# A change to a kernel

A Trainium2 kernel in raw Bass. Each change is traced through the code before it is run; then its result is given, and at the end why.

## The inputs

The reference program's inputs, by name, type and shape:

~~~text
x: float32 [2500, 256]
src: int32 [40000]
dst: int32 [40000]
edge_attr_64: float32 [40000, 64]
edge_type_8: int32 [40000]
edge_weight: float32 [40000]
L0_gnn_basis: float32 [4, 256, 256]
L0_gnn_comp: float32 [8, 4]
L0_gnn_loop_weight: float32 [256, 256]
L0_gnn_bias_param: float32 [256]
L0_ffn_router_w1: float32 [256, 128]
L0_ffn_router_b1: float32 [128]
L0_ffn_router_w2: float32 [128, 6]
L0_ffn_router_b2: float32 [6]
L0_ffn_expert_w1: float32 [6, 256, 256]
L0_ffn_expert_b1: float32 [6, 256]
L0_ffn_expert_w2: float32 [6, 256, 256]
L0_ffn_expert_b2: float32 [6, 256]
L0_ffn_expert_w3: float32 [6, 256, 256]
L0_ffn_expert_b3: float32 [6, 256]
L1_gnn_Wq: float32 [256, 256]
L1_gnn_bq: float32 [256]
L1_gnn_Wk: float32 [256, 256]
L1_gnn_bk: float32 [256]
L1_gnn_Wv: float32 [256, 256]
L1_gnn_bv: float32 [256]
L1_gnn_We: float32 [64, 32]
L1_gnn_be: float32 [32]
L1_gnn_Wo: float32 [256, 256]
L1_gnn_bo: float32 [256]
L1_gnn_ln1_g: float32 [256]
L1_gnn_ln1_b: float32 [256]
L1_gnn_ln2_g: float32 [256]
L1_gnn_ln2_b: float32 [256]
L1_gnn_W1: float32 [256, 1024]
L1_gnn_b1: float32 [1024]
L1_gnn_W2: float32 [1024, 256]
L1_gnn_b2: float32 [256]
L1_gnn_alpha: float32 [1]
L1_gnn_beta: float32 [1]
L1_ffn_router_w: float32 [8, 256]
L1_ffn_w1: float32 [8, 256, 256]
L1_ffn_b1: float32 [8, 256]
L1_ffn_w2: float32 [8, 256, 256]
L1_ffn_b2: float32 [8, 256]
~~~

## The kernel

This version passes the check below. Parts that the changes do not touch are left out, as marked.

~~~python
from contextlib import ExitStack
import concourse.bass as bass
from concourse import mybir
P = 128
N = 2500
NT = -(-N // P)
NP = NT * P
BT = 4
BLK = BT * P
NB = NP // BLK
D = 256
DK = D // P
E = 40000
G = 8
ET = -(-E // (P * G)) * G
EP = ET * P
W = 32
XS = NP // W
KS = ET + XS
ACCW = NP + W
# ... lines 21 to 23 left out
E0 = 6
E1 = 8
H = 8
DH = D // H
ED = 64
FF = 4 * D
FK = FF // P
# ... lines 31 to 35 left out
I32 = mybir.dt.int32
# ... lines 37 to 50 left out
class Tally:
    def __init__(self, sem, i=0, per=0, base=0):
        self.sem, self.i, self.per, self.n, self.base = sem, i, per, 0, base
    def at(self, n):
        return self.i * self.per + (self.base + n)
    def mark(self, ins):
        ins.then_inc(self.sem, 1)
        self.n += 1
    def wait(self, eng):
        eng.wait_ge(self.sem, self.at(self.n))
    def close(self):
        assert self.n == self.per, (self.n, self.per)
def settle(eng):
    eng.nop(nofuse=True)
def ds(a, n):
    return bass.ds(a, n)
# ... lines 67 to 69 left out
    def sb(self, name, shape, dt=F32):
        return self.ctx.enter_context(self.nc.sbuf_tensor(f"{self.prefix}_{name}", list(shape), dt))
    def ps(self, name, shape, dt=F32):
        return self.ctx.enter_context(self.nc.psum_tensor(f"{self.prefix}_{name}", list(shape), dt))
    def sem(self, name):
        return self.ctx.enter_context(self.nc.semaphore(f"{self.prefix}_{name}"))
def stage_tables(nc, d, g):
    with ExitStack() as ctx:
# ... lines 78 to 103 left out
        shapes_ready = m.sem("shapes_ready")
        ch = m.sem("chain")
# ... lines 106 to 112 left out
        with nc.Block() as block:
# ... lines 114 to 132 left out
            def _(pool):
                kw = dict(allow_small_or_imprecise_dtypes=True)
                nc.gpsimd.iota(diag[:, :], [[-1, P]], base=0, channel_multiplier=1, **kw)
                nc.gpsimd.iota(g.iota[:, :], [[1, W]], base=0, channel_multiplier=0, **kw)
                nc.gpsimd.iota(g.iota3[:, :], [[1, W], [0, 3]], base=0, channel_multiplier=0, **kw)
                nc.gpsimd.iota(pidx[:, :], [[0, 1]], base=0, channel_multiplier=1, **kw)
# ... lines 139 to 145 stand in the diff
                nc.vector.memset(g.eps[:, :], EPS)
                nc.vector.memset(g.none[:, :], 0.0)
                nc.vector.memset(g.coef[:, :, :], 0.0)
                t.mark(nc.vector.memset(g.dstrel[:, ET:KS + G], -1.0))
                dve.wait_ge(shapes_ready, 1)
# ... lines 151 to 269 left out
def stage_self_loop(nc, d, g):
    with ExitStack() as ctx:
        m = Mem(nc, ctx, "self")
        nm = Norm(m, 0, 1)
        xn = m.sb("xn", [P, BT, D])
# ... lines 275 to 277 left out
        ch = m.sem("chain")
        xn_ready = m.sem("xn_ready")
        turned = m.sem("turned")
        xnT_ready = m.sem("xnT_ready")
        y_ready = m.sem("y_ready")
        stored = m.sem("stored")
# ... lines 284 to 294 stand in the diff
                    xb = g.x[:, ds(i * BT, BT), :]
                    r = g.rows[:, ROW["bias0"][0]:ROW["bias0"][1]].unsqueeze(1).to_broadcast([P, BT, D])
                    t.mark(nc.vector.tensor_tensor(xb, psY[:, :, :], xb, ALU.add))
# ... lines 298 to 303 stand in the diff
                    norm_act(nc, act, g, nm, i, 1, 0)
                    act.wait_ge(turned, i + 1)
                    nc.scalar.copy(xnT[:, :, :], psT[:, :, :]).then_inc(xnT_ready, 1)
# ... lines 307 to 318 left out
            def _(sp):
                with sp.Fori(0, NB) as i:
                    sp.wait_ge(xn_ready, i + 1)
                    sp.dma_start(d.xn[ds(i * BLK, BLK), :].rearrange("(t p) c -> p t c", p=P), xn[:, :, :]).then_inc(stored, 16)
# ... lines 323 to 331 stand in the diff
        pool.wait_ge(free, i * (G // per) + (b // per + 1))
        settle(pool)
        nc.gpsimd.indirect_dma_start(ring[:, b, :], None, table[:, :],
                                     bass.IndirectOffsetOnAxis(ap=ixs[:, b:b + 1], axis=0)).then_inc(got[b], 16)
def free_at_first(nc, g, out, sem, n):
    nc.tensor.transpose(out, g.ident[0:32, 0:32], g.ident[0:32, 0:32]).then_inc(sem, n)
# ... lines 338 to 344 left out
def stage_gather0(nc, d, g):
    with ExitStack() as ctx:
        m = Mem(nc, ctx, "ga0")
        ixs = m.sb("ixs", [P, G], I32)
        xg = m.sb("xg", [P, G, D])
        oh = m.sb("oh", [P, 2, 4, W])
        M = m.sb("M", [P, 2, 4, NBASE, W])
        psZ = m.ps("psZ", [P, 4, 512])
        got = [m.sem(f"got{b}") for b in range(G)]
        copied = m.sem("copied")
# ... lines 355 to 357 left out
        z_added = m.sem("z_added")
        cleared = m.sem("cleared")
# ... lines 360 to 365 stand in the diff
                edge_loops(nc, pool, g, lambda i: gathers(nc, pool, g, xg, ixs, d.xn, got, copied, z_ready, 1, i))
            @block.vector
            def _(dve):
                nc.vector.memset(oh[:, 0, 0, :], 0.0).then_inc(z_added, 4)
                nc.vector.memset(g.ZT[:, :, :, :], 0.0).then_inc(cleared, 1)
                dve.wait_ge(cleared, 1)
                def build(i, h):
                    dve.wait_ge(z_ready, i * G + 4 * (h + 1))
                    at = ds(i * G + 4 * h, 4)
                    nc.vector.tensor_tensor(oh[:, h, :, :], g.iota[:, :].unsqueeze(1).to_broadcast([P, 4, W]),
                                            g.dstrel[:, at].unsqueeze(2).to_broadcast([P, 4, W]),
# ... lines 377 to 411 left out
def stage_bases(nc, d, g):
    with ExitStack() as ctx:
        m = Mem(nc, ctx, "bas")
        aT = m.sb("aT", [P, DK, BLK])
# ... lines 416 to 419 left out
        turned = m.sem("turned")
        added = m.sem("added")
        with nc.Block() as block:
            @block.tensor
            def _(pe):
                free_at_first(nc, g, psA[0:32, 0, 0:32], turned, 1)
                with pe.Fori(0, NB) as i:
                    pe.wait_ge(turned, i + 1)
                    for o in range(DK):
                        for b in range(NBASE):
                            for k in range(DK):
                                ins = nc.tensor.matmul(psA[:, o, :], g.basis[:, b, k, o * P:(o + 1) * P],
                                                       g.ZT[:, k, b, ds(i * BLK, BLK)],
# ... lines 433 to 439 stand in the diff
                    ins.then_inc(turned, 1)
            @block.scalar
            def _(act):
                with act.Fori(0, NB) as i:
                    for o in range(DK):
                        act.wait_ge(sums_ready, i * 2 + (o + 1))
                        act.wait_ge(turned, i + 1)
# ... lines 447 to 452 stand in the diff
                    nc.vector.tensor_tensor(xb, psB[:, :, :], xb, ALU.add).then_inc(added, 1)
# ... lines 454 to 502 left out
def vec(g, name, k=0):
    c = COL[name][0] + k
# ... lines 505 to 511 stand in the diff
    with ExitStack() as ctx:
# ... lines 513 to 515 left out
        xn = m.sb("xn", [P, BT, D])
# ... lines 517 to 520 left out
        acc = m.sb("acc", [P, BT, D])
        qkv = m.sb("qkv", [P, BT, 3 * D])
        q3 = m.sb("q3", [P, BT, 3, D], BF16)
        rest = m.sb("rest", [P, BT, D])
# ... lines 525 to 532 left out
        (s.chain, s.xn_ready, s.turned, s.xT_ready, s.hidden, s.rhT_ready, s.logits, s.gate_ready, s.gate_turned,
         s.gateT_ready, s.bias_mixed, s.acc_ready, s.a_ready, s.h1_ready, s.b_ready, s.h2_ready, s.c_ready, s.c_used,
         s.qkv_made, s.qkv_ready, s.part_made, s.rest_made, s.q3_ready, s.stored) = (m.sem(n) for n in names)
        with nc.Block() as block:
# ... lines 537 to 545 stand in the diff
                    gates_dve(nc, dve, g, r, t, i, E0, psW[:, 1, 0:BT * E0].rearrange("p (t e) -> p t e", t=BT), row(g, "rb2"), 2)
# ... lines 547 to 557 left out
                    for e in range(E0):
                        for q in range(BT):
                            if q % 2 == 0:
                                dve.wait_ge(s.c_ready, i * (E0 * BT) + (e * BT + q + 2))
                            dve.wait_ge(s.c_used, i * (E0 * BT) + (e * BT + q + 1))
                            nc.vector.scalar_tensor_tensor(out=acc[:, q, :], in0=psC[:, q, :], scalar=r.gate[:, q, e:e + 1],
                                                           in1=acc[:, q, :], op0=ALU.mult, op1=ALU.add).then_inc(s.c_used, 1)
                    dve.wait_ge(s.c_used, i * (E0 * BT) + (E0 * BT + BT))
                    xb = g.x[:, ds(i * BT, BT), :]
                    t.mark(nc.vector.tensor_tensor(xb, xb, acc[:, :, :], ALU.add))
# ... lines 568 to 574 stand in the diff
                        nc.vector.tensor_tensor(qkv[:, q, :], R[:, 0:3 * D], row(g, "qkvb"), ALU.add).then_inc(s.qkv_ready, 1)
                    dve.wait_ge(s.part_made, i * 2 + 1)
                    nc.vector.tensor_tensor(rest[:, :, :], qkv[:, :, 0:D], q3[:, :, 0, :], ALU.subtract).then_inc(s.rest_made, 1)
                    dve.wait_ge(s.part_made, i * 2 + 2)
                    nc.vector.tensor_tensor(q3[:, :, 2, :], rest[:, :, :], q3[:, :, 1, :], ALU.subtract).then_inc(s.q3_ready, 1)
                    t.close()
            @block.scalar
            def _(act):
                with act.Fori(0, NB) as i:
# ... lines 584 to 588 left out
                    for n, (what, e) in enumerate(order):
                        if what == "C":
                            continue
                        for o in range(DK):
                            src, ready, h, done, b = (psA, s.a_ready, h1, s.h1_ready, "eb1") if what == "A" else \
# ... lines 594 to 601 left out
                        if (what, e) == ("B", 1):
                            act.wait_ge(s.gate_turned, i + 1)
                            nc.scalar.copy(r.gateT[:, :], psC[0:E0, 0:2, :].rearrange("p a c -> p (a c)")).then_inc(s.gateT_ready, 1)
                            act.wait_ge(s.bias_mixed, i + 1)
                            nc.scalar.copy(acc[:, :, :], psW[:, :, :].rearrange("p a c -> p (a c)").rearrange("p (t c) -> p t c", t=BT)).then_inc(s.acc_ready, 1)
                    norm_act(nc, act, g, nm, i, 3, 1)
                    norm_act(nc, act, g, nm, i, 3, 2)
                    act.wait_ge(s.turned, i * 2 + 2)
                    for k in range(DK):
# ... lines 611 to 624 stand in the diff
                    pe.wait_ge(s.xT_ready, i * 2 + 1)
# ... lines 626 to 635 stand in the diff
                                                           start=(k == 0), stop=(k == DK - 1))
# ... lines 637 to 643 stand in the diff
                                                           start=(k == 0), stop=(k == DK - 1))
                                ins.then_inc(s.b_ready, 1)
                        if what == "C":
                            pe.wait_ge(s.h2_ready, i * (2 * E0) + (2 * e + 2))
                            for q in range(BT):
                                if q % 2 == 0:
                                    pe.wait_ge(s.c_used, i * (E0 * BT) + (e * BT + q + 2))
# ... lines 651 to 672 left out
                    pe.wait_ge(s.acc_ready, i + 1)
                    pe.wait_ge(s.xn_ready, i * 2 + 2)
                    turn(nc, g, psW, lambda q: xn[:, q, :]).then_inc(s.turned, 1)
                    pe.wait_ge(s.xT_ready, i * 2 + 2)
# ... lines 677 to 683 stand in the diff
                                                       start=(k == 0), stop=(k == DK - 1))
# ... lines 685 to 705 stand in the diff
                     (g.wo[0:D - 2 * VG, 2, :], d.wo[2 * VG:D, :])):
        sp.dma_start(dst, src).then_inc(g.loaded1, 16)
N_LOADED1 = 8
def stage_scores(nc, d, g):
    with ExitStack() as ctx:
        m = Mem(nc, ctx, "sco")
        ixs = m.sb("ixs", [P, G], I32)
        kg = m.sb("kg", [P, G, D])
        qw = m.sb("qw", [3 * W, G, D], BF16)
        eft = m.sb("eft", [ED + 1, 2, 4 * P])
        epb = m.sb("epb", [P, 2, 4, DH])
# ... lines 717 to 723 stand in the diff
        got = [m.sem(f"got{b}") for b in range(G)]
# ... lines 725 to 729 left out
        (s.copied, s.oh3_ready, s.turned, s.ohT_ready, s.ep_made, s.ep_ready, s.q_ready, s.with_ep, s.product,
         s.s_ready, s.ones) = (m.sem(n) for n in names)
# ... lines 732 to 744 stand in the diff
            @block.gpsimd
            def _(pool):
                edge_loops(nc, pool, g, lambda i: gathers(nc, pool, g, kg, ixs, d.k, got, s.copied, s.with_ep, 4, i))
            @block.sync
# ... lines 749 to 755 stand in the diff
# ... lines 756 to 762 left out
                            sp.dma_start(qw[:, b, :], d.q3[ds(w * 3, 3 * W), :]).then_inc(qw_got[b], 16)
# ... lines 764 to 766 left out
                with sp.If(over):
                    with sp.Fori(ET // G, KS // G) as i:
                        body(i, True)
# ... lines 770 to 779 stand in the diff
                def body(i):
# ... lines 781 to 788 stand in the diff
                        dve.wait_ge(s.with_ep, i * 2 + (h + 3))
                        dve.wait_ge(s.q_ready, i * 2 + (h + 3))
                        nc.vector.tensor_tensor(prod[:, h, :, :], prod[:, h, :, :], psQ[:, 4 * h:4 * h + 4, :], ALU.mult).then_inc(s.product, 1)
                        dve.wait_ge(s.product, i * 2 + (h + 3))
                        nc.vector.tensor_reduce(g.S[:, ds(i * G + 4 * h, 4), :].rearrange("p t a -> p (t a)"),
                                                prod[:, h, :, :].rearrange("p t (a c) -> p (t a) c", c=DH), AX.X, ALU.add).then_inc(s.s_ready, 1)
                        build(i + 1, h)
                for h in range(2):
# ... lines 797 to 813 stand in the diff
            @block.tensor
            def _(pe):
# ... lines 816 to 837 stand in the diff
# ... lines 838 to 841 left out
def stage_maximum(nc, d, g):
# ... lines 843 to 845 left out
    with ExitStack() as ctx:
        m = Mem(nc, ctx, "max")
        R = m.sb("R", [P, NG, H, P])
# ... lines 849 to 862 left out
        ch, tn, pk, bk = m.sem("chain"), m.sem("turned"), m.sem("picked"), m.sem("back")
# ... lines 864 to 866 left out
        with nc.Block() as block:
# ... lines 868 to 895 left out
            def _(dve):
                t = Tally(ch)
                T = [0]
                def turned(n=1):
# ... lines 900 to 969 left out
def stage_gather1(nc, d, g):
    with ExitStack() as ctx:
        m = Mem(nc, ctx, "ga1")
        ixs = m.sb("ixs", [P, G], I32)
        vg = m.sb("vg", [P, G, D])
        oh = m.sb("oh", [P, 2, 4, W])
        pv = m.sb("pv", [P, 2, 4, 3 * VG])
        psO = m.ps("psO", [P, 4, 512])
        got = [m.sem(f"got{b}") for b in range(G)]
        names = ("copied", "oh_ready", "pv_ready", "o_ready", "o_added", "cleared", "moved")
        s = Names()
        (s.copied, s.oh_ready, s.pv_ready, s.o_ready, s.o_added, s.cleared, s.moved) = (m.sem(n) for n in names)
# ... lines 982 to 987 stand in the diff
                edge_loops(nc, pool, g, lambda i: gathers(nc, pool, g, vg, ixs, d.v, got, s.copied, s.pv_ready, 4, i))
# ... lines 989 to 994 stand in the diff
# ... lines 995 to 1004 left out
                def body(i):
                    for h in range(2):
# ... lines 1007 to 1010 left out
                        nc.vector.tensor_tensor(pv[:, h, :, 0:D].rearrange("p t (a c) -> p t a c", c=DH),
                                                vg[:, 4 * h:4 * h + 4, :].rearrange("p t (a c) -> p t a c", c=DH),
                                                p8.unsqueeze(3).to_broadcast([P, 4, H, DH]), ALU.mult).then_inc(s.pv_ready, 1)
                    for h in range(2):
                        dve.wait_ge(s.o_ready, i * 2 + (h + 3))
# ... lines 1016 to 1022 stand in the diff
# ... lines 1023 to 1027 left out
            def _(pe):
                free_at_first(nc, g, psO[0:32, 3, 0:32], s.o_ready, 2)
                def body(i):
# ... lines 1031 to 1037 stand in the diff
                                                       oh[:, h, j, :], start=True, stop=True)
                        ins.then_inc(s.o_ready, 1)
                edge_loops(nc, pe, g, body)
def stage_feed_forward(nc, d, g):
    with ExitStack() as ctx:
        m = Mem(nc, ctx, "ff")
# ... lines 1044 to 1049 stand in the diff
        xT = m.sb("xT", [P, DK, BLK])
        h = m.sb("h", [P, FK, BLK])
# ... lines 1052 to 1060 left out
        with nc.Block() as block:
            @block.gpsimd
            def _(pool):
# ... lines 1064 to 1069 left out
                nc.gpsimd.affine_select(out=head[:, :, :], in_=head[:, :, :], compare_op=ALU.is_ge, fill=0.0, base=DH - 1 - first,
                                        pattern=[[-VG, 3], [-1, VG]], channel_multiplier=DH).then_inc(s.head_ready, 1)
# ... lines 1072 to 1075 left out
                        sp.dma_start(w_sb[:, e, :, :], w[e].rearrange("(k p) o -> p k o", p=P)).then_inc(g.weights1, 16)
# ... lines 1077 to 1084 stand in the diff
                    t.mark(ins)
# ... lines 1086 to 1098 left out
                    t.mark(nc.vector.scalar_tensor_tensor(out=ub, in0=y[:, :, :], scalar=row(g, "beta"), in1=ub, op0=ALU.mult, op1=ALU.add))
# ... lines 1100 to 1111 stand in the diff
                        nc.scalar.activation(aT[:, o, :], psW[:, o, :], ACT.Identity, bias=ab[:, o:o + 1],
                                             scale=row(g, "alpha")).then_inc(s.aT_ready, 1)
                    norm_act(nc, act, g, nm, i, 1, 0)
                    act.wait_ge(s.turned, i + 1)
# ... lines 1116 to 1119 left out
                    for f in range(FK):
                        act.wait_ge(s.h_made, i * FK + (f + 1))
                        nc.scalar.activation(h[:, f, :], ps3[:, f % 4, :], ACT.Gelu, bias=vec(g, "gb1", f)).then_inc(s.h_ready, 1)
            @block.tensor
# ... lines 1124 to 1130 stand in the diff
                    pe.wait_ge(s.o_ready, i + 1)
                    for o in range(DK):
                        for j in range(3):
                            K = VG if j < 2 else D - 2 * VG
                            ins = nc.tensor.matmul(psW[:, o, :], g.wo[0:K, j, o * P:(o + 1) * P], den[0:K, j, :],
# ... lines 1136 to 1142 stand in the diff
                    ins.then_inc(s.a_turned, 1)
                    pe.wait_ge(s.xn_ready, i + 1)
                    turn(nc, g, psW, lambda q: xn[:, q, :]).then_inc(s.turned, 1)
# ... lines 1146 to 1157 stand in the diff
                                                   start=(f == 0), stop=(f == FK - 1))
                    ins.then_inc(s.y_made, 1)
def stage_experts1(nc, d, g):
# ... lines 1161 to 1163 left out
    with ExitStack() as ctx:
        m = Mem(nc, ctx, "ex1")
        nm = Norm(m, 0, 1)
        r = Router(m, E1)
# ... lines 1168 to 1173 stand in the diff
        psC = m.ps("psC", [P, BT, D])
        names = ("chain", "xn_ready", "turned", "xT_ready", "logits", "gate_ready", "gate_turned", "gateT_ready", "bias_mixed",
                 "acc_ready", "a_ready", "h1_ready", "c_ready", "c_used", "out_ready", "stored")
        s = Names()
        (s.chain, s.xn_ready, s.turned, s.xT_ready, s.logits, s.gate_ready, s.gate_turned, s.gateT_ready,
         s.bias_mixed, s.acc_ready, s.a_ready, s.h1_ready, s.c_ready, s.c_used, s.out_ready, s.stored) = (m.sem(n) for n in names)
        with nc.Block() as block:
# ... lines 1181 to 1188 stand in the diff
                    gates_dve(nc, dve, g, r, t, i, E1, psW[:, 1, 0:BT * E1].rearrange("p (t e) -> p t e", t=BT), None, 1)
# ... lines 1190 to 1197 left out
                    t.wait(dve)
# ... lines 1199 to 1208 stand in the diff
                                dve.wait_ge(s.c_ready, i * (E1 * BT) + (e * BT + q + 2))
                            dve.wait_ge(s.c_used, i * (E1 * BT) + (e * BT + q + 1))
                            nc.vector.scalar_tensor_tensor(out=acc[:, q, :], in0=psC[:, q, :], scalar=r.gate[:, q, e:e + 1],
                                                           in1=acc[:, q, :], op0=ALU.mult, op1=ALU.add).then_inc(s.c_used, 1)
                    dve.wait_ge(s.c_used, i * (E1 * BT) + (E1 * BT + BT))
                    nc.vector.tensor_tensor(acc[:, :, :], acc[:, :, :], g.x[:, ds(i * BT, BT), :], ALU.add).then_inc(s.out_ready, 1)
                    t.close()
            @block.scalar
            def _(act):
                with act.Fori(0, NB) as i:
# ... lines 1219 to 1223 left out
                    for e in range(E1):
                        for o in range(DK):
                            act.wait_ge(s.a_ready, i * (2 * E1) + (2 * e + o + 1))
                            nc.scalar.activation(h1[:, e % 2, o, :], psA[:, e % 2, o, :], ACT.Gelu,
                                                 bias=vec(g, "mb1", 2 * e + o)).then_inc(s.h1_ready, 1)
                        if e == 1:
                            act.wait_ge(s.gate_turned, i + 1)
                            nc.scalar.copy(r.gateT[:, :], psC[0:E1, 0:2, :].rearrange("p a c -> p (a c)")).then_inc(s.gateT_ready, 1)
            @block.tensor
# ... lines 1233 to 1239 stand in the diff
                    for q in range(BT):
# ... lines 1241 to 1244 left out
                    for what, e in order:
# ... lines 1246 to 1265 left out
                        if what == "C":
                            pe.wait_ge(s.h1_ready, i * (2 * E1) + (2 * e + 2))
                            for q in range(BT):
                                if q % 2 == 0:
                                    pe.wait_ge(s.c_used, i * (E1 * BT) + (e * BT + q + 2))
                                for k in range(DK):
                                    ins = nc.tensor.matmul(psC[:, q, :], h1[:, e % 2, k, q * P:(q + 1) * P], g.mw2[:, e, k, :],
                                                           start=(k == 0), stop=(k == DK - 1))
# ... lines 1274 to 1283 stand in the diff
    "x": ([NP, D], F32), "src": ([P, ET], I32), "dst": ([P, ET], I32), "typ": ([P, ET], I32), "ew": ([P, ET], F32),
    "eft": ([ED, EP], F32), "cols": ([P, NCOL], F32), "rows": ([1, NROW], F32),
    "basis": ([NBASE, D, D], F32), "loopw": ([D, D], F32), "rw1": ([D, RH], F32), "rw2": ([RH, E0], F32),
# ... lines 1287 to 1291 left out
def program(nc, stages=99):
    d, g = Names(), Names()
    (d.x, d.src, d.dst, d.typ, d.ew, d.eft, d.cols, d.rows, d.basis, d.loopw, d.rw1, d.rw2, d.w1, d.w2, d.w3, d.b3,
     d.wq, d.wk, d.wv, d.we, d.be, d.wo, d.f1, d.f2, d.rt, d.mw1, d.mw2, d.mb2) = \
        (nc.dram_tensor(f"in_{name}", shape, dt, kind="ExternalInput").ap() for name, (shape, dt) in IN.items())
    d.out = nc.dram_tensor("out_0", [NP, D], F32, kind="ExternalOutput").ap()
    d.xn, d.k, d.v = (nc.dram_tensor(f"table_{name}", [NP, D], F32).ap() for name in ("xn", "k", "v"))
    d.q3 = nc.dram_tensor("table_q3", [3 * ACCW, D], BF16).ap()
    with ExitStack() as ctx:
# ... lines 1301 to 1303 left out
        g.iota = m.sb("iota", [P, W])
# ... lines 1305 to 1323 stand in the diff
        g.b3 = m.sb("b3", [E0, D])
        g.experts = m.sb("experts", [P, 3 * E0, DK, D])
        g.w1, g.w2, g.w3 = (g.experts[:, j * E0:(j + 1) * E0, :, :] for j in range(3))
# ... lines 1327 to 1347 left out
        g.we = m.sb("we", [ED + 1, DH])
# ... lines 1349 to 1355 stand in the diff
        debug_out(nc, d, g, stages, g.u if stages == 3.5 else None)
# ... lines 1357 to 1360 left out
        g.S = m.sb("S", [P, KS, H])
# ... lines 1362 to 1423 left out
~~~

## The check

Each version is built for the chip and then run in the instruction-level simulator with its race detector on. The run must end, and the outputs must be finite and agree with the reference within bounds. A version can fail by a data race, a semaphore race, a deadlock, NaN or inf, wrong values, a read of memory that it has not written, or a refusal by the build. The simulator fills memory that was never written with NaN and refuses most reads of bytes that still belong to an earlier tile. The race detector takes semaphore waits and drains, with what follows from them, as order. Queue order serves between TensorE's matmuls and transposes, except in the row-tile case below; on another engine it does not order a compute instruction's write after an earlier compute instruction's read, whatever the distance. It also counts as data races, when nothing orders them, two engines on one PSUM bank and 32-partition quadrant, reads included; two matmuls from different row tiles of one tiling mode into one bank and quadrant; and two Pool instructions in which different Q7 cores both read or both write the same 16 partitions, the cores being counted from each operand's start partition. A wait on an engine's compute instruction covers its earlier compute instructions. Most reads of SBUF or PSUM bytes last written under another tensor's name are refused, padding included.

## Change 1, to the kernel above

~~~diff
--- before.py
+++ after.py
@@ -139,7 +139,7 @@
                 nc.gpsimd.iota(tidx[:, :], [[1, ET]], base=0, channel_multiplier=0, **kw)
                 nc.gpsimd.iota(g.rev[:, :], [[-1, E1]], base=E1, channel_multiplier=0, **kw)
                 nc.gpsimd.iota(g.tile[:, 0:ET], [[1, ET]], base=0, channel_multiplier=0)
-                nc.gpsimd.memset(g.srcI[:, ET:KS], 0).then_inc(shapes_ready, 1)
+                nc.gpsimd.memset(g.srcI[:, ET:KS + G], 0).then_inc(shapes_ready, 1)
             @block.vector
             def _(dve):
                 t = Tally(ch)
@@ -284,11 +284,9 @@
         with nc.Block() as block:
             @block.vector
             def _(dve):
-                nc.vector.memset(g.one[:, :], 1.0).then_inc(g.ready, 1)
+                nc.vector.memset(xn[0:1, 0, 0:1], 0.0).then_inc(ch, 1)
                 with dve.Fori(0, NB) as i:
-                    t = Tally(ch, i, 4)
-                    dve.wait_ge(stored, i * 16)
-                    dve.wait_ge(turned, i)
+                    t = Tally(ch, i, 4, 1)
                     norm_dve(nc, dve, g, nm, t, i, 1, 0, lambda q: g.x[:, ds(i * BT + q, 1), :].rearrange("p a c -> p (a c)"),
                              lambda q: xn[:, q, :], xn_ready)
                     dve.wait_ge(y_ready, i + 1)
@@ -298,6 +296,7 @@
                     t.wait(dve)
                     t.mark(nc.vector.tensor_tensor(xb, xb, r, ALU.add))
                     t.close()
+                    dve.wait_ge(stored, i * 16 + 16)
             @block.scalar
             def _(act):
                 with act.Fori(0, NB) as i:
@@ -323,9 +322,12 @@
                 sp.wait_ge(stored, 16 * NB)
 def index_copies(nc, act, g, ixs, got, copied, i):
     for b in range(G):
-        act.wait_ge(got[b], i * 16)
+        act.wait_ge(got[b], i * 16 + 16)
         settle(act)
-        nc.scalar.copy(ixs[:, b:b + 1], g.srcI[:, ds(i * G + b, 1)]).then_inc(copied, 1)
+        nc.scalar.copy(ixs[:, b:b + 1], g.srcI[:, ds(i * G + (G + b), 1)]).then_inc(copied, 1)
+def first_indices(nc, g, ixs, copied):
+    for b in range(G):
+        nc.scalar.copy(ixs[:, b:b + 1], g.srcI[:, b:b + 1]).then_inc(copied, 1)
 def gathers(nc, pool, g, ring, ixs, table, got, copied, free, per, i):
     for b in range(G):
         pool.wait_ge(copied, i * G + (b + 1))
@@ -360,6 +362,7 @@
         with nc.Block() as block:
             @block.scalar
             def _(act):
+                first_indices(nc, g, ixs, copied)
                 edge_loops(nc, act, g, lambda i: index_copies(nc, act, g, ixs, got, copied, i))
             @block.gpsimd
             def _(pool):
@@ -433,7 +436,7 @@
                                                        start=(b == 0 and k == 0), stop=(b == NBASE - 1 and k == DK - 1))
                         ins.then_inc(sums_ready, 1)
                     pe.wait_ge(aT_ready, i * 2 + 2)
-                    pe.wait_ge(added, i)
+                    pe.wait_ge(added, i + 1)
                     for q in range(BT):
                         for k in range(DK):
                             ins = nc.tensor.transpose(psB[:, q, k * P:(k + 1) * P], aT[:, k, q * P:(q + 1) * P], g.ident[:, :])
@@ -447,6 +450,7 @@
                         nc.scalar.copy(aT[:, o, :], psA[:, o, :]).then_inc(aT_ready, 1)
             @block.vector
             def _(dve):
+                nc.vector.memset(aT[0:1, 0, 0:1], 0.0).then_inc(added, 1)
                 with dve.Fori(0, NB) as i:
                     dve.wait_ge(turned, i + 2)
                     xb = g.x[:, ds(i * BT, BT), :]
@@ -505,7 +509,7 @@
     return g.cols[:, c:c + 1]
 def row(g, name):
     return g.rows[:, ROW[name][0]:ROW[name][1]]
-def stage_experts0(nc, d, g, later):
+def stage_experts0(nc, d, g):
     order = []
     for e in range(-1, E0 + 1):
         order += [(s, x) for s, x in (("A", e + 1), ("B", e), ("C", e - 1)) if 0 <= x < E0]
@@ -537,9 +541,11 @@
             @block.vector
             def _(dve):
                 nc.vector.memset(rest[0:1, 0, 0:1], 0.0).then_inc(s.c_used, BT)
+                nc.vector.memset(rest[0:1, 0, 1:2], 0.0).then_inc(s.qkv_ready, BT)
+                nc.vector.memset(rest[0:1, 0, 2:3], 0.0).then_inc(s.chain, 1)
                 dve.wait_ge(g.weights0, 16 * 3 * E0)
                 with dve.Fori(0, NB) as i:
-                    t = Tally(s.chain, i, 28)
+                    t = Tally(s.chain, i, 28, 1)
                     norm_dve(nc, dve, g, nm, t, i, 3, 0, lambda q: g.x[:, ds(i * BT + q, 1), :].rearrange("p a c -> p (a c)"),
                              lambda q: xn[:, q, :], s.xn_ready)
                     dve.wait_ge(s.logits, i + 1)
@@ -568,7 +574,7 @@
                     ub = lambda q: g.u[:, ds(i * BT + q, 1), :].rearrange("p a c -> p (a c)")
                     norm_dve(nc, dve, g, nm, t, i, 3, 1, lambda q: g.x[:, ds(i * BT + q, 1), :].rearrange("p a c -> p (a c)"), ub)
                     norm_dve(nc, dve, g, nm, t, i, 3, 2, ub, lambda q: xn[:, q, :], s.xn_ready)
-                    dve.wait_ge(s.stored, i * 48)
+                    dve.wait_ge(s.stored, i * 48 + 16)
                     for q in range(BT):
                         dve.wait_ge(s.qkv_made, i * BT + (q + 1))
                         R = (psA if q % 2 == 0 else psB)[:, :, :].rearrange("p a c -> p (a c)")
@@ -611,14 +617,14 @@
                         ins = nc.scalar.activation(xT[:, k, :], psW[:, k, :], ACT.Identity, bias=vec(g, "ln1_b", k),
                                                    scale=vec(g, "ln1_g", k))
                     ins.then_inc(s.xT_ready, 1)
-                    act.wait_ge(s.qkv_ready, i * BT + BT)
+                    act.wait_ge(s.qkv_ready, i * BT + 2 * BT)
                     nc.scalar.copy(q3[:, :, 0, :], qkv[:, :, 0:D]).then_inc(s.part_made, 1)
                     act.wait_ge(s.rest_made, i + 1)
                     nc.scalar.copy(q3[:, :, 1, :], rest[:, :, :]).then_inc(s.part_made, 1)
             @block.tensor
             def _(pe):
                 pe.wait_ge(g.weights0, 16 * 3 * E0)
-                pe.wait_ge(later, 16)
+                pe.wait_ge(g.qkv_loaded, 48)
                 with pe.Fori(0, NB) as i:
                     pe.wait_ge(s.xn_ready, i * 2 + 1)
                     turn(nc, g, psW, lambda q: xn[:, q, :]).then_inc(s.turned, 1)
@@ -626,10 +632,11 @@
                     for k in range(DK):
                         ins = nc.tensor.matmul(psW[:, 0, :], g.rw1[:, k, :], xT[:, k, :], start=(k == 0), stop=(k == DK - 1))
                     ins.then_inc(s.hidden, 1)
-                    pe.wait_ge(s.qkv_ready, i * BT)
+                    pe.wait_ge(s.qkv_ready, i * BT + BT)
                     for what, e in order:
                         if what == "A":
-                            pe.wait_ge(s.h1_ready, i * (2 * E0) + 2 * e)
+                            if e >= 1:
+                                pe.wait_ge(s.h1_ready, i * (2 * E0) + 2 * e)
                             for o in range(DK):
                                 for k in range(DK):
                                     ins = nc.tensor.matmul(psA[:, o, :], g.w1[:, e, k, o * P:(o + 1) * P], xT[:, k, :],
@@ -637,7 +644,8 @@
                                 ins.then_inc(s.a_ready, 1)
                         if what == "B":
                             pe.wait_ge(s.h1_ready, i * (2 * E0) + (2 * e + 2))
-                            pe.wait_ge(s.h2_ready, i * (2 * E0) + 2 * e)
+                            if e >= 1:
+                                pe.wait_ge(s.h2_ready, i * (2 * E0) + 2 * e)
                             for o in range(DK):
                                 for k in range(DK):
                                     ins = nc.tensor.matmul(psB[:, o, :], g.w2[:, e, k, o * P:(o + 1) * P], h1[:, e % 2, k, :],
@@ -677,7 +685,7 @@
                     for q in range(BT):
                         R = psA if q % 2 == 0 else psB
                         if q >= 2:
-                            pe.wait_ge(s.qkv_ready, i * BT + (q - 1))
+                            pe.wait_ge(s.qkv_ready, i * BT + (BT + q - 1))
                         for j, (a, b) in enumerate(((0, 512), (512, 768))):
                             for k in range(DK):
                                 ins = nc.tensor.matmul(R[:, j, 0:b - a], xT[:, k, q * P:(q + 1) * P], g.wqkv[:, k, a:b],
@@ -685,21 +693,20 @@
                         ins.then_inc(s.qkv_made, 1)
             @block.sync
             def _(sp):
-                load_later(sp, d, g, later)
+                load_later(sp, d, g, s.stored)
                 with sp.Fori(0, NB) as i:
-                    sp.wait_ge(s.qkv_ready, i * BT + BT)
+                    sp.wait_ge(s.qkv_ready, i * BT + 2 * BT)
                     for j, table in ((1, d.k), (2, d.v)):
                         sp.dma_start(table[ds(i * BLK, BLK), :].rearrange("(t p) c -> p t c", p=P),
                                      qkv[:, :, j * D:(j + 1) * D]).then_inc(s.stored, 16)
                     sp.wait_ge(s.q3_ready, i + 1)
                     sp.dma_start(d.q3[ds(i * (3 * BLK), 3 * BLK), :].rearrange("(t p s) c -> p t s c", p=P, s=3),
                                  q3[:, :, :, :]).then_inc(s.stored, 16)
-                sp.wait_ge(s.stored, 48 * NB)
-def load_later(sp, d, g, later):
+                sp.wait_ge(s.stored, 48 * NB + 16)
+def load_later(sp, d, g, stored):
     for j, w in enumerate((d.wq, d.wk, d.wv)):
         sp.dma_start(g.wqkv[:, :, j * D:(j + 1) * D], w.rearrange("(k p) o -> p k o", p=P)).then_inc(g.qkv_loaded, 16)
-    sp.wait_ge(g.qkv_loaded, 48)
-    sp.dma_start(d.q3[3 * NP:3 * ACCW, :], g.none[0:3 * W, :]).then_inc(later, 16)
+    sp.dma_start(d.q3[3 * NP:3 * ACCW, :], g.none[0:3 * W, :]).then_inc(stored, 16)
     for dst, src in ((g.f1[:, :, :], d.f1.rearrange("(k p) o -> p k o", p=P)), (g.f2[:, :, :], d.f2.rearrange("(k p) o -> p k o", p=P)),
                      (g.rt[:, :, :], d.rt.rearrange("(k p) o -> p k o", p=P)), (g.mb2[:, :], d.mb2), (g.we[0:ED, :], d.we),
                      (g.we[ED:ED + 1, :], d.be), (g.wo[:, 0:2, :], d.wo[0:2 * VG, :].rearrange("(j p) o -> p j o", p=VG)),
@@ -717,7 +724,7 @@
         oh3 = m.sb("oh3", [P, 2, 4, 3 * W], BF16)
         ohT = m.sb("ohT", [3 * W, 2, 4 * P], BF16)
         prod = m.sb("prod", [P, 2, 4, D])
-        spare = m.sb("spare", [1, 2])
+        spare = m.sb("spare", [1, 5])
         psT = [m.ps(f"psT{h}", [P, 1024], BF16) for h in range(2)]
         psE = m.ps("psE", [P, 512])
         psQ = m.ps("psQ", [P, G, D])
@@ -732,13 +739,16 @@
         with nc.Block() as block:
             @block.scalar
             def _(act):
+                first_indices(nc, g, ixs, s.copied)
+                nc.scalar.copy(spare[0:1, 0:1], g.eps[0:1, 0:1]).then_inc(s.ohT_ready, 1)
+                nc.scalar.copy(spare[0:1, 1:2], g.eps[0:1, 0:1]).then_inc(s.ep_ready, 1)
                 def body(i):
                     index_copies(nc, act, g, ixs, got, s.copied, i)
                     for h in range(2):
-                        act.wait_ge(s.turned, i * 2 + (h + 2))
+                        act.wait_ge(s.turned, i * 2 + (h + 3))
                         act.wait_ge(s.q_ready, i * 2 + (h + 1))
                         nc.scalar.copy(ohT[:, h, :], psT[h][0:3 * W, 0:4 * P]).then_inc(s.ohT_ready, 1)
-                        act.wait_ge(s.ep_made, i * 2 + (h + 2))
+                        act.wait_ge(s.ep_made, i * 2 + (h + 3))
                         act.wait_ge(s.with_ep, i * 2 + (h + 1))
                         nc.scalar.copy(epb[:, h, :, :].rearrange("p t c -> p (t c)"), psE[:, 0:4 * DH]).then_inc(s.ep_ready, 1)
                 edge_loops(nc, act, g, body)
@@ -749,7 +759,7 @@
             def _(sp):
                 def body(i, extra):
                     for h in range(2):
-                        sp.wait_ge(s.ep_made, i * 2 + h)
+                        sp.wait_ge(s.ep_made, i * 2 + (h + 1))
                         if not extra:
                             sp.dma_start(eft[0:ED, h, :], d.eft[:, ds((i * G + 4 * h) * P, 4 * P)]).then_inc(eft_got[h], 64)
                         for j in range(4):
@@ -770,10 +780,11 @@
             @block.vector
             def _(dve):
                 nc.vector.memset(eft[ED:ED + 1, :, :], 1.0).then_inc(s.ones, 1)
-                nc.vector.memset(spare[0:1, 0:1], 0.0).then_inc(s.with_ep, 2)
-                nc.vector.memset(spare[0:1, 1:2], 0.0).then_inc(s.product, 2)
+                nc.vector.memset(spare[0:1, 2:3], 0.0).then_inc(s.with_ep, 2)
+                nc.vector.memset(spare[0:1, 3:4], 0.0).then_inc(s.product, 2)
+                nc.vector.memset(spare[0:1, 4:5], 0.0).then_inc(s.s_ready, 1)
                 def build(i, h):
-                    dve.wait_ge(s.turned, i * 2 + h)
+                    dve.wait_ge(s.turned, i * 2 + (h + 1))
                     nc.vector.tensor_tensor(oh3[:, h, :, :], g.iota3[:, :].unsqueeze(1).to_broadcast([P, 4, 3 * W]),
                                             g.dstrel[:, ds(i * G + 4 * h, 4)].unsqueeze(2).to_broadcast([P, 4, 3 * W]),
                                             ALU.is_equal).then_inc(s.oh3_ready, 1)
@@ -781,8 +792,8 @@
                     for h in range(2):
                         for j in range(4):
                             dve.wait_ge(got[4 * h + j], i * 16 + 16)
-                        dve.wait_ge(s.ep_ready, i * 2 + (h + 1))
-                        dve.wait_ge(s.s_ready, i * 2 + h)
+                        dve.wait_ge(s.ep_ready, i * 2 + (h + 2))
+                        dve.wait_ge(s.s_ready, i * 2 + (h + 1))
                         nc.vector.tensor_tensor(prod[:, h, :, :].rearrange("p t (a c) -> p t a c", c=DH),
                                                 kg[:, 4 * h:4 * h + 4, :].rearrange("p t (a c) -> p t a c", c=DH),
                                                 epb[:, h, :, :].unsqueeze(2).to_broadcast([P, 4, H, DH]), ALU.add).then_inc(s.with_ep, 1)
@@ -797,17 +808,17 @@
                     build(0, h)
                 with dve.Fori(0, ET // G) as i:
                     body(i)
-                dve.wait_ge(s.s_ready, 2 * ET // G)
+                dve.wait_ge(s.s_ready, 2 * ET // G + 1)
                 over = dve.value_load(g.over[0:1, 0:1], min_val=0, max_val=2 * NP)
                 with dve.If(over):
                     with dve.Fori(ET // G, KS // G) as i:
                         body(i)
-                    dve.wait_ge(s.s_ready, 2 * KS // G)
+                    dve.wait_ge(s.s_ready, 2 * KS // G + 1)
                     with dve.Fori(0, XS) as k:
                         tl = dve.value_load(g.tile[0:1, ds(k + ET, 1)], min_val=0, max_val=ET - 1)
                         Sd = g.S[:, ds(tl, 1), :]
                         nc.vector.tensor_tensor(Sd, Sd, g.S[:, ds(k + ET, 1), :], ALU.add).then_inc(s.s_ready, 1)
-                        dve.wait_ge(s.s_ready, k + (2 * KS // G + 1))
+                        dve.wait_ge(s.s_ready, k + (2 * KS // G + 2))
                 S0 = g.S[:, 0:ET, :]
                 nc.vector.scalar_tensor_tensor(out=S0, in0=S0, scalar=DH ** -0.5,
                                                in1=g.ew[:, :].unsqueeze(2).to_broadcast([P, ET, H]), op0=ALU.mult, op1=ALU.mult)
@@ -816,22 +827,22 @@
                 pe.wait_ge(s.ones, 1)
                 pe.wait_ge(g.loaded1, 16 * N_LOADED1)
                 free_at_first(nc, g, psE[0:32, 0:32], s.q_ready, 2)
-                free_at_first(nc, g, psE[0:32, 32:64], s.turned, 1)
-                free_at_first(nc, g, psE[0:32, 64:96], s.ep_made, 1)
+                free_at_first(nc, g, psE[0:32, 32:64], s.turned, 2)
+                free_at_first(nc, g, psE[0:32, 64:96], s.ep_made, 2)
                 def body(i):
                     for h in range(2):
                         pe.wait_ge(s.oh3_ready, i * 2 + (h + 1))
-                        pe.wait_ge(s.ohT_ready, i * 2 + h)
+                        pe.wait_ge(s.ohT_ready, i * 2 + (h + 1))
                         for j in range(4):
                             ins = nc.tensor.transpose(psT[h][0:3 * W, j * P:(j + 1) * P], oh3[:, h, j, :], g.identb[:, :])
                         ins.then_inc(s.turned, 1)
                         pe.wait_ge(eft_got[h], i * 64 + 64)
-                        pe.wait_ge(s.ep_ready, i * 2 + h)
+                        pe.wait_ge(s.ep_ready, i * 2 + (h + 1))
                         for j in range(4):
                             ins = nc.tensor.matmul(psE[:, j * DH:(j + 1) * DH], eft[:, h, j * P:(j + 1) * P], g.we[:, :],
                                                    start=True, stop=True)
                         ins.then_inc(s.ep_made, 1)
-                        pe.wait_ge(s.ohT_ready, i * 2 + (h + 1))
+                        pe.wait_ge(s.ohT_ready, i * 2 + (h + 2))
                         pe.wait_ge(s.product, i * 2 + (h + 1))
                         for j in range(4):
                             b = 4 * h + j
@@ -982,6 +993,7 @@
         with nc.Block() as block:
             @block.scalar
             def _(act):
+                first_indices(nc, g, ixs, s.copied)
                 edge_loops(nc, act, g, lambda i: index_copies(nc, act, g, ixs, got, s.copied, i))
             @block.gpsimd
             def _(pool):
@@ -989,6 +1001,7 @@
             @block.vector
             def _(dve):
                 nc.vector.memset(oh[0:1, 0, 0, 0:1], 0.0).then_inc(s.pv_ready, 2)
+                nc.vector.memset(oh[0:1, 0, 0, 1:2], 0.0).then_inc(s.o_added, 1)
                 nc.vector.memset(g.oacc[:, :, :], 0.0).then_inc(s.cleared, 1)
                 dve.wait_ge(s.cleared, 1)
                 over = dve.value_load(g.over[0:1, 0:1], min_val=0, max_val=2 * NP)
@@ -1016,7 +1029,7 @@
                         for j in range(4):
                             b = 4 * h + j
                             w = dve.value_load(g.win[0:1, ds(i * G + b, 1)], min_val=0, max_val=NP)
-                            dve.wait_ge(s.o_added, i * G + b)
+                            dve.wait_ge(s.o_added, i * G + (b + 1))
                             o = g.oacc[:, :, ds(w, W)]
                             nc.vector.tensor_tensor(o, psO[0:VG, h, j * 3 * W:(j + 1) * 3 * W].rearrange("p (c w) -> p c w", c=3),
                                                     o, ALU.add).then_inc(s.o_added, 1)
@@ -1031,7 +1044,7 @@
                     for h in range(2):
                         pe.wait_ge(s.oh_ready, i * 2 + (h + 1))
                         pe.wait_ge(s.pv_ready, i * 2 + (h + 3))
-                        pe.wait_ge(s.o_added, i * G + 4 * h)
+                        pe.wait_ge(s.o_added, i * G + (4 * h + 1))
                         for j in range(4):
                             for c in range(3):
                                 ins = nc.tensor.matmul(psO[0:VG, h, (j * 3 + c) * W:(j * 3 + c + 1) * W], pv[:, h, j, c * VG:(c + 1) * VG],
@@ -1044,6 +1057,7 @@
         nm = Norm(m, 0, 1)
         head = m.sb("head", [VG, 3, VG])
         ab = m.sb("ab", [P, DK])
+        ab1 = m.sb("ab1", [P, 1])
         den = m.sb("den", [VG, 3, BLK])
         aT = m.sb("aT", [P, DK, BLK])
         xn = m.sb("xn", [P, BT, D])
@@ -1077,8 +1091,9 @@
             @block.vector
             def _(dve):
                 nc.vector.tensor_scalar(ab[:, :], g.cols[:, COL["bo"][0]:COL["bo"][1]], row(g, "alpha"), None, ALU.mult).then_inc(s.ab_ready, 1)
+                nc.vector.memset(y[0:1, 0, 0:1], 0.0).then_inc(s.chain, 1)
                 with dve.Fori(0, NB) as i:
-                    t = Tally(s.chain, i, 9)
+                    t = Tally(s.chain, i, 8, 1)
                     for j in range(3):
                         dve.wait_ge(s.den_made, i * 3 + (j + 1))
                         ins = nc.vector.tensor_scalar(den[:, j, :], ps3[0:VG, j, :], 0.5, None, ALU.max)
@@ -1100,12 +1115,11 @@
                     t.wait(dve)
                     xb = g.x[:, ds(i * BT, BT), :]
                     t.mark(nc.vector.tensor_tensor(xb, xb, ub, ALU.add))
-                    t.wait(dve)
-                    t.mark(nc.vector.memset(y[0:1, 0, 0:1], 0.0))
                     t.close()
             @block.scalar
             def _(act):
                 act.wait_ge(s.ab_ready, 1)
+                nc.scalar.copy(ab1[:, :], ab[:, 0:1]).then_inc(s.h_ready, 1)
                 with act.Fori(0, NB) as i:
                     for o in range(DK):
                         act.wait_ge(s.a_made, i * 2 + (o + 1))
@@ -1124,7 +1138,7 @@
             def _(pe):
                 pe.wait_ge(s.head_ready, 3)
                 with pe.Fori(0, NB) as i:
-                    pe.wait_ge(s.h_ready, i * FK)
+                    pe.wait_ge(s.h_ready, i * FK + 1)
                     for j in range(3):
                         nc.tensor.matmul(ps3[0:VG, j, :], head[:, j, :], g.oacc[:, 2, ds(i * BLK, BLK)], start=True,
                                          stop=True).then_inc(s.den_made, 1)
@@ -1136,7 +1150,7 @@
                                                    start=(j == 0), stop=(j == 2))
                         ins.then_inc(s.a_made, 1)
                     pe.wait_ge(s.aT_ready, i * 2 + 2)
-                    pe.wait_ge(s.chain, i * 9)
+                    pe.wait_ge(s.chain, i * 8 + 1)
                     for q in range(BT):
                         for k in range(DK):
                             ins = nc.tensor.transpose(psY[:, q, k * P:(k + 1) * P], aT[:, k, q * P:(q + 1) * P], g.ident[:, :])
@@ -1146,12 +1160,12 @@
                     pe.wait_ge(s.xT_ready, i + 1)
                     for f in range(FK):
                         if f >= 4:
-                            pe.wait_ge(s.h_ready, i * FK + (f - 3))
+                            pe.wait_ge(s.h_ready, i * FK + (f - 2))
                         for k in range(DK):
                             ins = nc.tensor.matmul(ps3[:, f % 4, :], g.f1[:, k, f * P:(f + 1) * P], xT[:, k, :],
                                                    start=(k == 0), stop=(k == DK - 1))
                         ins.then_inc(s.h_made, 1)
-                    pe.wait_ge(s.h_ready, i * FK + FK)
+                    pe.wait_ge(s.h_ready, i * FK + (FK + 1))
                     for q in range(BT):
                         for f in range(FK):
                             ins = nc.tensor.matmul(psY[:, q, :], h[:, f, q * P:(q + 1) * P], g.f2[:, f, :],
@@ -1168,6 +1182,7 @@
         xn = m.sb("xn", [P, BT, D])
         xT = m.sb("xT", [P, DK, BLK])
         h1 = m.sb("h1", [P, 2, DK, BLK])
+        spare = m.sb("spare", [1, DH])
         acc = m.sb("acc", [P, BT, D])
         psW = m.ps("psW", [P, 2, 512])
         psA = m.ps("psA", [P, 2, 2, 512])
@@ -1181,8 +1196,10 @@
             @block.vector
             def _(dve):
                 nc.vector.memset(acc[0:1, 0, 0:1], 0.0).then_inc(s.c_used, BT)
+                nc.vector.memset(acc[0:1, 0, 1:2], 0.0).then_inc(s.chain, 1)
+                nc.vector.memset(acc[0:1, 0, 2:3], 0.0).then_inc(s.acc_ready, 1)
                 with dve.Fori(0, NB) as i:
-                    t = Tally(s.chain, i, 23)
+                    t = Tally(s.chain, i, 23, 1)
                     norm_dve(nc, dve, g, nm, t, i, 1, 0, lambda q: g.x[:, ds(i * BT + q, 1), :].rearrange("p a c -> p (a c)"),
                              lambda q: xn[:, q, :], s.xn_ready)
                     dve.wait_ge(s.logits, i + 1)
@@ -1199,10 +1216,10 @@
                     mix_dve(nc, dve, r, t, E1, r.m[:, :, 0], r.m[:, :, 1], s.gate_ready)
                     dve.wait_ge(s.gate_ready, i + 1)
                     dve.wait_ge(s.bias_mixed, i + 1)
-                    dve.wait_ge(s.stored, i * 16)
+                    dve.wait_ge(s.stored, i * 16 + 16)
                     nc.vector.tensor_tensor(acc[:, :, :], psW[:, :, :].rearrange("p a c -> p (a c)").rearrange("p (t c) -> p t c", t=BT),
                                             xn[:, :, :], ALU.add).then_inc(s.acc_ready, 1)
-                    dve.wait_ge(s.acc_ready, i + 1)
+                    dve.wait_ge(s.acc_ready, i + 2)
                     for e in range(E1):
                         for q in range(BT):
                             if q % 2 == 0:
@@ -1233,7 +1250,7 @@
             def _(pe):
                 pe.wait_ge(g.weights1, 16 * 2 * E1)
                 with pe.Fori(0, NB) as i:
-                    pe.wait_ge(s.acc_ready, i)
+                    pe.wait_ge(s.acc_ready, i + 1)
                     pe.wait_ge(s.xn_ready, i + 1)
                     turn(nc, g, psW, lambda q: xn[:, q, :]).then_inc(s.turned, 1)
                     pe.wait_ge(s.xT_ready, i + 1)
@@ -1274,10 +1291,11 @@
                                 ins.then_inc(s.c_ready, 1)
             @block.sync
             def _(sp):
+                sp.dma_start(spare[:, :], d.be).then_inc(s.stored, 16)
                 with sp.Fori(0, NB) as i:
                     sp.wait_ge(s.out_ready, i + 1)
                     sp.dma_start(d.out[ds(i * BLK, BLK), :].rearrange("(t p) c -> p t c", p=P), acc[:, :, :]).then_inc(s.stored, 16)
-                sp.wait_ge(s.stored, 16 * NB)
+                sp.wait_ge(s.stored, 16 * NB + 16)
 class Names:
     pass
 IN = {
@@ -1305,19 +1323,17 @@
         g.iota3 = m.sb("iota3", [P, 3 * W])
         g.rev = m.sb("rev", [P, E1])
         g.eps = m.sb("eps", [P, 1])
-        g.one = m.sb("one", [P, 1])
         g.none = m.sb("none", [P, D], BF16)
         g.cols = m.sb("cols", [P, NCOL])
         g.rows = m.sb("rows", [P, NROW])
         g.x = m.sb("x", [P, NT, D])
-        g.srcI = m.sb("srcI", [P, KS], I32)
+        g.srcI = m.sb("srcI", [P, KS + G], I32)
         g.ew = m.sb("ew", [P, ET])
         g.dstF = m.sb("dstF", [P, ET])
         g.dstrel = m.sb("dstrel", [P, KS + G])
         g.win = m.sb("win", [1, KS], I32)
         g.tile = m.sb("tile", [1, KS], I32)
         g.over = m.sb("over", [1, 1], I32)
-        g.ready = m.sem("ready")
         g.weights0 = m.sem("weights0")
         g.rw1 = m.sb("rw1", [P, DK, RH])
         g.rw2 = m.sb("rw2", [P, E0])
@@ -1349,7 +1365,7 @@
         g.wo = m.sb("wo", [VG, 3, D])
         g.loaded1 = m.sem("loaded1")
         g.qkv_loaded = m.sem("qkv_loaded")
-        stage_experts0(nc, d, g, m.sem("later"))
+        stage_experts0(nc, d, g)
         later_stages(nc, d, g, stages)
 def later_stages(nc, d, g, stages):
     if stages < 4:
~~~

### Trace

1. Hunks in order.
- tables: Pool memset of `g.srcI` now runs to KS+G.
- self: priming memset of `xn` on `ch`, Tally base 1, `turned` wait removed, `stored` wait moved to the trip's end.
- `index_copies`: `got[b]` threshold and column shift by one group; new `first_indices` fills `ixs`.
- gather0: ACT calls it.
- bases: DVE memset of `aT[0:1, 0, 0:1]` raises `added`; PE waits i+1.
- experts0: two more memsets in `rest`; `chain`, `qkv_ready` and `stored` shift; `later` goes; two waits become conditional.
- scores: `spare` grows to 5; `ohT_ready`, `ep_ready`, `s_ready`, `turned`, `ep_made` shift.
- gather1: memset in `oh` raises `o_added`.
- feed_forward: `ab1`, `h_ready` +1, chain 9 to 8 with base 1.
- experts1: `spare` DMA, memsets in `acc`, `chain`, `acc_ready`, `stored` shift.
- program: `one` and `ready` removed, `srcI` widened.

2. Columns of `srcI`. ET = 320, XS = 80, KS = 400. The last over trip is i = 49: column 49*8+8+7 = 407, inside 408. The memset covers 320..407. Without overflow, trip i = 39 reads columns 320..327, which are written. Growth is 32 bytes per partition. Closed.

3. `ixs` handshake. `first_indices` raises `copied` to 8; gather (i=0, b) waits b+1. ACT then waits `got[b]` >= 16 before overwriting `ixs[:, b]`, so the gather has finished reading. Trip 1: ACT's earlier copies bring 16, Pool waits 8+b+1. Each DMA slot has its own semaphore, and the next DMA on it waits for the copy that follows the full 16. Closed.

4. self. The `xn` memset is a DVE write of a buffer the DVE itself fills. The `turned` removal: `y_ready` i+1 comes from PE after it has read the transposed tile, and so after the turn. DVE waits `stored` 16(i+1) before trip i+1 rewrites `xn`; SP issues one store per trip. In trip 0 the `ch` thresholds all sit one higher, so they take in the memset. The body of `norm_dve` is left out; nothing printed leaves a hole.

5. bases. The new line is `nc.vector.memset(aT[0:1, 0, 0:1], 0.0).then_inc(added, 1)`. Does anything order it against ACT's `nc.scalar.copy(aT[:, o, :], psA[:, o, :])`, which for o = 0 writes partition 0, column 0 of the same buffer?
- ACT in trip 0 waits `sums_ready` >= 1 and `turned` >= 1. Both are raised by PE.
- PE raises `turned` to 1 in `free_at_first`, waits `turned` >= 1, runs the matmuls for o = 0 and raises `sums_ready`. It has waited for nothing from DVE so far.
- PE waits `added` >= 1 only after `pe.wait_ge(aT_ready, i * 2 + 2)`, that is, after both ACT copies. This orders the memset before PE's transposes, not before ACT's copy.
- DVE waits for nothing before the memset, and its next wait, `turned` i+2, comes after it.
So the DVE write and the ACT write of `aT[0, 0, 0]` have no path between them in either direction. The architecture page of the Trainium skill says engines run independently and synchronise only through semaphores. The suspicion is confirmed: if the memset landed late it would also put a zero over a real value. The threshold arithmetic itself is sound: the memset gives 1, each trip adds 1, trip i waits i+1.

6. Could a block barrier help? Both instructions lie in the same `nc.Block()`, so a block barrier orders earlier stages only. The hunk prints PE's waits down to the transposes, and ACT's two waits stand directly above its copy. No line between can supply an edge.

7. experts0. The `rest` memsets write bytes 0, 1 and 2, distinct elements; the writer of `rest` in the loop is DVE after many chain waits, and ACT reads it after `rest_made`. `qkv_ready` starts at 4; PE waits 4i+4, ACT and SP wait 4i+8. At q = 2 PE waits 4i+5, one add done; correct. `stored` is 16 from the `q3` padding DMA; DVE waits 16 in trip 0, and the k and v stores need `qkv_ready` 8, which follows that wait, so no other increment can meet it. PE now waits `qkv_loaded` 48 itself. For e = 0, the dropped `h1_ready` wait was 12i; the previous trip's C steps on PE had already waited `h2_ready`, whose producers come behind h1 on ACT. For B at e = 0 the C at e = 5 waited for 12 h2 copies. Both hold.

8. scores. ACT writes `spare` 0 and 1, DVE writes 2, 3 and 4: disjoint. `build(0, h)` waits `turned` h+1 against a primed 2; `build(i+1, h)` waits 2i+h+3, which is 2 plus the transposes up to (i, h). ACT waits 2i+h+3 likewise. `ep_made` for SP is 2i+h+1, the earlier use of the same half. `ohT_ready` and `ep_ready` start at 1, with every reader one higher; `s_ready` too, including the ends at 2*KS//G+1.

9. gather1, feed_forward, experts1. `o_added` starts at 1; PE waits 8i+4h+1 and DVE 8i+b+1. Lines 1023 to 1027 are left out. In feed_forward `ab1` reads `ab` after `ab_ready`; ps3 reuse at f = 4 waits 16-bit-free count 8i+2, one prime plus one Gelu, correct. The chain ends each trip at 8i+9, and PE's next trip waits exactly that. In experts1 `acc` is written by DVE only before the store, and `spare` is a separate DMA target; DVE waits 16 before the first output store can be issued.

10. Correction to step 9: the ps3 count is `i * FK + 2` at f = 4, with FK = 8; the description there as bit-free means nothing.

11. Weighing. Most priming increments write scratch or a buffer their own engine fills. In bases the primed cell belongs to `aT`, filled by ACT, and ACT never takes an edge from `added`. That gap exists on every schedule, and the race detector goes by semaphore order, not timing. The later stages show nothing earlier or surer. The expected first failure is a data race on `aT` between DVE and ACT.

Verdict before the run: it fails with a data race (chance of passing: 4 in 100).

### Result

The version failed with a data race.

~~~text
RaceCondition: Single-core race (core 0)
WRITE(bas_aT) without proper synchronization with prior op WRITE(bas_aT) which is DVE instruction #642, but this WRITE is only synchronized with DVE instructions through #641.
Prior Instruction I-1601 : DVE Memset out=[dt.float32@bas_aT_set:[[1024, 1], [1, 1]]] mode=Const constant=0  update:S[bas_added]++1
Current Instruction I-1591 : ACT TensorCopy wait:S[bas_turned]>=R[Activation_tmp_1588] out=[dt.float32@bas_aT_set:[[1024, 128], [1, 512]]] in=[dt.float32@bas_psA_set:[[1024, 128], [1, 512]]]  update:S[bas_aT_ready]++1
~~~

## Trying a fix

Step 5 found this fault: I-1601 is the DVE memset of `aT` raising `added`, I-1591 the ACT copy into `aT`, waiting on `turned`. ACT is synchronized with DVE only through #641, one short of the memset, #642. The priming write needs a cell no other engine touches.

~~~diff
--- before.py
+++ after.py
@@ -416,4 +416,5 @@
     with ExitStack() as ctx:
         m = Mem(nc, ctx, "bas")
+        spare = m.sb("spare", [1, 1])
         aT = m.sb("aT", [P, DK, BLK])
         psA = m.ps("psA", [P, DK, BLK])
@@ -451,5 +452,5 @@
             @block.vector
             def _(dve):
-                nc.vector.memset(aT[0:1, 0, 0:1], 0.0).then_inc(added, 1)
+                nc.vector.memset(spare[0:1, 0:1], 0.0).then_inc(added, 1)
                 with dve.Fori(0, NB) as i:
                     dve.wait_ge(turned, i + 2)
~~~

Only DVE writes `spare` and nothing reads it, so the memset no longer meets ACT's copy. It still brings `added` to 1, and the wait for i + 1 keeps its meaning. The new tensor takes a few bytes per partition beside the small `aT`, which likely fits. The main risk is a later fault in experts0, scores or feed_forward that this race hid; their printed counts agree. Chance of passing: 86 in 100.

The patched version passed the check.

The run confirms that the patch clears the reported race and that the check finds no second fault in the later stages; the version was not run on a chip. The patch cures the fault: `added` still starts at 1, no order is added and no part of the change is lost. "The priming write needs a cell no other engine touches" is too strong: a wait by ACT on `added` >= 1 before its first copy would also order the two writes.

## Why change 1 failed

The deciding rule, from the check, is that two engines' writes of the same bytes need a path of waits or drains between them. Before the change none was needed here: in the printed lines only ACT wrote `aT`, and `added` was raised by DVE's add into `g.x` alone. The Trainium skill's architecture page calls unsynchronised access to the same memory a real hazard.

On a chip, a memset landing after the copy and before the transposes would put a zero over a real value. That needs DVE to trail PE's matmuls, likely rare; not run.

The trace in hindsight. The forecast was right, and by the real cause. Step 5 decided it, by walking ACT's waits back to PE and finding `added` tested only after `aT_ready`; step 6 closed the remaining way to an edge.

Step 7 is false in "The `rest` memsets write bytes 0, 1 and 2": they write elements 0, 1 and 2, which in 4-byte floats are bytes 0 to 3, 4 to 7 and 8 to 11. Its finding of distinct cells stands. Step 11's "ACT never takes an edge from `added`" is too wide: from trip 1 on, ACT waits `turned` >= i + 1, which PE raised after its wait on `added`. Only ACT's copies in trip 0 lack the edge, and that is enough for the race.

Step 4 rested partly on left-out lines: `norm_dve` and PE's turn before `y_ready`. Step 11's "Most priming increments write scratch or a buffer their own engine fills" leaves the feed-forward memset of `y` unexamined, whose other writers are not printed. The failing run settled the `aT` pair and left the later stages open; the patched version kept that memset of `y` and the new thresholds of the other stages, and the check found no fault in them.

To carry over. When a write is added only to prime a semaphore, find every other engine that reads or writes its target bytes and check that the priming write is ordered, in one direction or the other, against each of those accesses. A later reader's wait on that semaphore does not by itself order the other writer.
